# A change to a kernel

A Trainium2 kernel in raw Bass. Each change is traced through the code before it is run; then its result is given, and at the end why.

## The inputs

From the reference program:

~~~python
kernel_name = 'mk_recurrent_d1_jaxref_r4_9cc255'
~~~

The reference program's inputs, by name, type and shape:

~~~text
L0_attn_u: float32 [8, 1024, 256]
L0_attn_D: float32 [256]
L0_attn_Lambda_re: float32 [64]
L0_attn_Lambda_im: float32 [64]
L0_attn_log_dt: float32 [256]
L0_attn_W_re: float32 [256, 64]
L0_attn_W_im: float32 [256, 64]
L0_ffn_w_gate: float32 [704, 256]
L0_ffn_w_up: float32 [704, 256]
L0_ffn_w_down: float32 [256, 704]
~~~

## The kernel

This version passes the check below. Parts that the changes do not touch are left out, as marked.

~~~python
from contextlib import ExitStack
import numpy as np
import concourse.bass as bass
from concourse import mybir
F32 = mybir.dt.float32
F16 = mybir.dt.float16
BF16 = mybir.dt.bfloat16
U32 = mybir.dt.uint32
I32 = mybir.dt.int32
ALU = mybir.AluOpType
ACT = mybir.ActivationFunctionType
AX_X = mybir.AxisListType.X
AX_XY = mybir.AxisListType.XY
RMAX = bass.bass_isa.ReduceOp.max
P = 128
SEQS, LSEQ, H = 8, 1024, 256
NT = SEQS * LSEQ // P
NP = NT // 2
# ... lines 19 to 21 left out
I = 704
BLK = 16
NB = I // BLK
XB = H // BLK
KT = H // P
NC = 2 * (NB + XB)
# ... lines 28 to 35 stand in the diff
SHRINK = 1.0 + 2.0 ** -22
XS = 2.0 ** 11
CS = 2.0 ** 8
MAGIC = 1.5 * 2.0 ** 23
SQ = 0.15625 * 2.0 ** 22
# ... lines 41 to 47 stand in the diff
    def mark(self, ins):
        ins.then_inc(self.sem, 1)
        self.n = self.n + 1
        return ins
    def settle(self, upto=None):
        self.eng.wait_ge(self.sem, self.n if upto is None else upto)
def after(eng, sem, value):
    if not isinstance(value, int) or value > 0:
        eng.wait_ge(sem, value)
def build(nc, u, u_rev, D, Lre, Lim, logdt, Wre, Wim, wg, wu, wd, out):
    kpad = nc.dram_tensor("kpad", (H, 2, 3 * P), F16)
    u_t = u.rearrange("s l h -> (s l) h").rearrange("(t p) h -> p t h", p=P)
    urev = u_rev.rearrange("t p h -> p t h")
    out_t = out.rearrange("s l h -> (s l) h").rearrange("(t p) h -> p t h", p=P)
    with ExitStack() as ctx:
        ctx.enter_context(nc.allow_non_contiguous_dma(reason="a small load of D"))
        def sb(name, shape, dt):
# ... lines 65 to 71 stand in the diff
        wdl = sb("wdl", [P, RT, H], F16)
        id16 = sb("id16", [P, P], F16)
        rstd = sb("rstd", [P, NT], F32)
        nmr = sb("nmr", [P, NT], F32)
        con = sb("con", [P, 8], F32)
        work = sb("work", [P, 14336], F32)
        sm = sb("sm", [P, 864], F32)
# ... lines 79 to 83 left out
        hilo = [carve(2 * I).bitcast(F16).rearrange("p (t c) -> p t c", t=2) for _ in range(2)]
        sg = carve(I)
        hT = [carve(I).bitcast(F16).rearrange("p (c t) -> p c t", c=NC11) for _ in range(2)]
        tpl_words = [carve(4 * 2 * P) for _ in range(2)]
        tpl = [words.bitcast(F16).rearrange("p (r c) -> p r c", c=2 * P) for words in tpl_words]
        LATE = used[0]
        vb = [carve(NC * BLK) for _ in range(2)]
        rbuf = carve(NC * BLK // 2)
        xhl_xT = work[:, used[0]:used[0] + 8 * H]
        xhl_words = carve(4 * H)
        xhl = [xhl_words[:, 2 * H * i:2 * H * (i + 1)].bitcast(F16).rearrange("p (t c) -> p t c", t=2) for i in range(2)]
        xT_words = carve(4 * H)
        xT = [xT_words[:, 2 * H * i:2 * H * (i + 1)].bitcast(F16).rearrange("p (t c k) -> p t c k", t=2, c=4) for i in range(2)]
        xin = [v[:, 2 * I:].rearrange("p (t h) -> p t h", t=2) for v in vb]
        by_blk = [v.rearrange("p (c k) -> p c k", k=BLK) for v in vb]
        d_bf, r_f16 = (rbuf.bitcast(dt).rearrange("p (c k) -> p c k", k=BLK) for dt in (BF16, F16))
# ... lines 100 to 104 left out
        HB, XH = slice(0, 2 * NB), slice(2 * NB, NC)
        bm, s_, rs, fl = (small(NC) for _ in range(4))
        b6 = rs
        shi = small(NC).bitcast(BF16).rearrange("p (c i) -> p c i", i=JI)
        slo = small(NC).bitcast(F16).rearrange("p (c i) -> p c i", i=JI)
# ... lines 110 to 116 stand in the diff
        p_hT2 = ps[:, 0:I].bitcast(F16).rearrange("p (c t) -> p c t", c=NC11)
# ... lines 118 to 129 stand in the diff
        s_wn = sem("s_wn")
        s_d = sem("s_d")
# ... lines 132 to 177 left out
        nm_ok = sem("nm_ok")
        fl_ok = sem("fl_ok")
# ... lines 180 to 186 stand in the diff
        x_r = sem("x_r")
        x_hl = sem("x_hl")
        x_tp = sem("x_tp")
        x_tc = sem("x_tc")
# ... lines 191 to 193 left out
        gu_p = sem("gu_p")
        sg_a = sem("sg_a")
        h_v = sem("h_v")
        v_v = sem("v_v")
        sq_a = sem("sq_a")
        p2_v = sem("p2_v")
# ... lines 200 to 202 left out
        hl_v = sem("hl_v")
        hT_p = sem("hT_p")
# ... lines 205 to 213 stand in the diff
        WW = 2 * RW + 2 * I
        scr, late = [0], [LATE - 1024]
# ... lines 216 to 233 left out
        stt = early[:, 1792:1792 + NT * 6]
        kt = lasting(256)
        kh = lasting(128).bitcast(F16)
        kl = lasting(128).bitcast(F16)
# ... lines 238 to 240 left out
        rn_r = lasting(2 * NT)
# ... lines 242 to 244 left out
        mean, va, sq0, rq = (early[:, 1792 + NT * (6 + i):1792 + NT * (7 + i)] for i in range(4))
        xflat = xh[:, :, :, :, :].rearrange("p q a t c -> p (q a t c)").bitcast(F32)
# ... lines 247 to 268 left out
        def part_of(cols, out, part, width, scale):
            q = r_f16[:, cols, :].rearrange("p (t b) k -> p t (b k)", b=width // BLK)
            o = out[:, :, part * width:(part + 1) * width]
            sc = scale[:, cols, :].rearrange("p c (o i) -> p c o i", o=1)
            return q, o, sc.to_broadcast([P, cols.stop - cols.start, JO, JI])
        def columns(x, ch):
            return slice(0 if ch else 2 * NB, NC if x else 2 * NB)
        def pieces(x, ch):
            c = columns(x, ch)
            if not ch:
                return [c]
            middle = NC // 2 if x else NB
            return [slice(0, middle), slice(middle, c.stop)]
        def pieces_before(it):
            return 2 * it + 1 if not isinstance(it, int) or it > 0 else it + 2
        C_GATE, C_FLOOR, C_DOWN, C_CONV, C_ROUND = range(5)
        w_out = []
        for n in range(8):
            mat, part, k = n // 4, n // 2 % 2, n % 2
            w_out.append((ps[:, 512 * n:512 * n + I // 2].bitcast(F16), wgu[:, part, k, mat * I:mat * I + I]))
        for n in range(5):
            dst, c0, chunks = (wdh, 4 * n, NC11) if n < 3 else (wdl, 4 * (n - 3), RT)
            c = min(4, chunks - c0)
            w_out.append((ps[:, 512 * n:512 * n + 128 * c].bitcast(F16).rearrange("p (c h) -> p c h", h=H),
                          dst[:, c0:c0 + c, :]))
        block = ctx.enter_context(nc.Block())
        NF = NT // 4
# ... lines 296 to 301 stand in the diff
                after(sp, x_r, p - 1)
                sp.dma_start(xin[1 - par], u_t[:, bass.ds(p * 2, 2), :]).then_inc(x_in[par], 16)
            sp.dma_start(dt, bass.AP(logdt.tensor, logdt.offset, [[0, P], [1, H]])).then_inc(s_small, 16)
            for m, w in enumerate((Lre, Lim)):
                dst = (lre, lim)[m]
                for half in range(2):
                    sp.dma_start(dst[64 * half:64 * half + 64, :], w.rearrange("(n o) -> n o", o=1)).then_inc(s_small, 16)
            for m, w in enumerate((Wre, Wim)):
                for half in range(2):
                    sp.dma_start(wn[:, m, :, 64 * half:64 * half + 64],
                                 w.rearrange("(t p) n -> p t n", p=P)).then_inc(s_wn, 16)
            sp.wait_ge(s_const, 2)
            sp.dma_start(dk[0:16, :], D.rearrange("(o g) -> o g", g=16)).then_inc(s_d, 16)
            for m, w in enumerate((wg, wu)):
                base = wraw[:, m * RW:(m + 1) * RW].rearrange("p (t k) -> p t k", k=H)
                sp.dma_start(base[:, 0:RT - 1, :], w[0:(RT - 1) * P, :].rearrange("(t p) k -> p t k", p=P)).then_inc(s_w, 16)
                sp.dma_start(base[0:I - (RT - 1) * P, RT - 1, :], w[(RT - 1) * P:I, :]).then_inc(s_w, 16)
            sp.dma_start(wraw[:, 2 * RW:].rearrange("p (t i) -> p t i", t=2),
                         wd.rearrange("(t p) i -> p t i", p=P)).then_inc(s_w, 16)
            for i in range(4):
                sp.dma_start(gbuf[:, 16 * i:16 * i + 16, :], urev[:, 16 * i:16 * i + 16, :]).then_inc(s_xa[i], 16)
            for p in range(2):
                load_x(p, p)
            sp.wait_ge(k_zero, 1)
            for lo in (0, 2 * P - 1):
                w = P - 1 if lo == 0 else P
                sp.dma_start(kpad.ap()[:, :, lo:lo + w].rearrange("(p a) b i -> p (a b) i", p=P),
                             zero.bitcast(F16).rearrange("p (r i) -> p r i", i=P)[:, :, 0:w]).then_inc(k_pad, 16)
            load_x(2, 0)
            def store_filter():
                sp.wait_ge(k_split, 2)
                for part, src in enumerate((kh, kl)):
                    for a in range(8):
                        sp.dma_start(
                            bass.AP(kpad, part * 3 * P + P - 1 + 16 * a, [[16 * 6 * P, 16], [6 * P, 16], [1, 16]]),
                            src[16 * a:16 * a + 16, :].rearrange("p (g b) -> p g b", b=16)).then_inc(k_dram, 16)
            def load_t(n, par):
# ... lines 339 to 356 stand in the diff
            sp.wait_ge(w_ca, 6)
            load_t(0, 0)
            sp.wait_ge(x_hl, 2 * S_CONV + 4)
            load_t(1, 1)
            with sp.Fori(0, (S_OUT - S_CONV) // 2 - 1) as q:
                for par in range(2):
                    load_x(q * 2 + (S_CONV + par + 3), 1 - par)
                    for k in range(4):
                        load_t(q * 8 + (4 * par + k + 2), k % 2)
            for it in (S_OUT - 2, S_OUT - 1):
# ... lines 367 to 388 stand in the diff
            nc.gpsimd.memset(dk, 0.0).then_inc(s_const, 1)
            for t in (id16[:], id32):
# ... lines 391 to 400 left out
            def tables(it, x, ch):
                cols = columns(x, ch)
                pool.wait_ge(b6_v, it + 1)
# ... lines 404 to 409 stand in the diff
                if ch:
                    own.settle()
                    own.mark(nc.gpsimd.tensor_scalar(ti.bitcast(I32), ei.bitcast(I32), -EXP1, (254 + 11) * EXP1,
                                                     ALU.mult, ALU.add))
                    own.settle()
                    own.mark(nc.gpsimd.tensor_tensor(
                        s_[:, HB].rearrange("p (t b) -> p t b", t=2), b6[:, HB].rearrange("p (t b) -> p t b", t=2),
                        ti.rearrange("p (t o) -> p t o", o=1).to_broadcast([P, 2, NB]), ALU.mult))
                own.settle()
                s2 = s_[:, cols].rearrange("p (c i) -> p c i", i=1).to_broadcast([P, cols.stop - cols.start, JI])
                own.mark(nc.gpsimd.tensor_copy(shi[:, cols, :], s2))
                own.settle()
                nc.gpsimd.tensor_tensor(slo[:, cols, :], s2, shi[:, cols, :], ALU.subtract).then_inc(tb_p, 1)
                if ch:
                    after(pool, gs_a, it - 1)
# ... lines 425 to 444 stand in the diff
                nc.gpsimd.tensor_tensor(q, q, sc, ALU.mult).then_inc(w_v, 1)
            pool.wait_ge(w_max, 1)
# ... lines 447 to 449 left out
            for m in range(2):
                rows = uu[:, 16 + 8 * m:24 + 8 * m, :]
                own.mark(nc.gpsimd.tensor_tensor(rows, rows, wt[:, m, :].rearrange("p (o h) -> p o h", o=1)
                                                 .to_broadcast([P, 8, H]), ALU.mult))
            own.settle()
            nc.gpsimd.tensor_tensor(uu[:, 16:24, :], uu[:, 16:24, :], uu[:, 24:32, :], ALU.add).then_inc(k_aw, 1)
            for n, cols in enumerate((slice(0, RW), slice(2 * RW, WW))):
                pool.wait_ge(w_e, n + 1)
                own.mark(nc.gpsimd.tensor_tensor(wraw[:, cols], we[n], wraw[:, cols], ALU.subtract))
                own.settle()
                nc.gpsimd.tensor_tensor(wraw[:, cols], we[n], wraw[:, cols], ALU.subtract).then_inc(w_rp, 1)
# ... lines 461 to 464 left out
            q, sc = by_block(w_dn, 2 * nbk, WW // BLK)
            nc.gpsimd.tensor_tensor(q, q, sc, ALU.mult).then_inc(w_d, 1)
# ... lines 467 to 473 stand in the diff
                    pool.wait_ge(x_hl, 2 * (it + 3))
# ... lines 475 to 496 stand in the diff
                for t in range(4):
                    tile = gbuf[:, bass.ds(g * 4 + t, 1), :].rearrange("p o h -> p (o h)")
                    ins = nc.scalar.activation(tile, tile, ACT.Identity, scale=rs_c[:, bass.ds(g * 4 + t, 1)],
                                               bias=nm_c[:, bass.ds(g * 4 + t, 1)])
                ins.then_inc(a_xs, 1)
# ... lines 502 to 508 stand in the diff
                    tile = xin[1 - par][:, t, :]
                    ins = nc.scalar.activation(tile, tile, ACT.Identity, scale=rstd[:, bass.ds(p * 2 + t, 1)],
                                               bias=nmr[:, bass.ds(p * 2 + t, 1)])
                ins.then_inc(x_n, 1)
            def x_copy(p, par):
                act.wait_ge(x_tp, p + 1)
                after(act, gu_p, p * 2 - 2)
                nc.scalar.copy(xT[par], p_xT).then_inc(x_tc, 1)
            def h_copy(n, par, src=p_hT):
                act.wait_ge(hT_p, n + 1)
                after(act, dn_p, n - 1)
                nc.scalar.copy(hT[par], src).then_inc(hT_a, 1)
            def silu_gate(m):
                act.wait_ge(gu_p, m + 1)
                after(act, h_v, m)
                nc.scalar.activation(sg, p_gu[:, 0:I], ACT.Silu, scale=con[:, C_GATE:C_GATE + 1]).then_inc(sg_a, 1)
            def silu_out(n, t, par, src=None):
                act.wait_ge(dn_p, n + 1)
# ... lines 527 to 578 stand in the diff
            nc.scalar.activation(dt, dt, ACT.Exp).then_inc(k_exp, 1)
            nc.scalar.activation(lre, lre, ACT.Exp).then_inc(k_exp, 1)
            act.wait_ge(k_log, 1)
            for r in range(8):
                ins = nc.scalar.activation(uu[:, 24 + r, :], ang, ACT.Identity, scale=float(16 * r), bias=phi[:, 2:3])
            ins.then_inc(k_row4, 1)
# ... lines 585 to 588 left out
            for i in range(4):
                act.wait_ge(k_ang, i + 1)
                nc.scalar.activation(uu[:, 8 * i:8 * i + 8, :], uu[:, 8 * i:8 * i + 8, :], ACT.Sin, scale=-6.2831845
                                     ).then_inc(k_sin, 1)
            rows = [(r, r) for r in range(16)] + [(16 + r, 16 * r) for r in range(8)]
            for r, m in rows:
                nc.scalar.activation(kk[:, r, :], lgm, ACT.Exp, scale=float(m)).then_inc(k_sin, 1)
            act.wait_ge(w_v, 2)
            for d, cols in zip(w_d16, W_COLS):
                nc.scalar.activation(d, wraw[:, cols], ACT.Square, scale=float(SQ ** 0.5)).then_inc(w_sq, 1)
            act.wait_ge(w_sq, 3)
            for n, d in enumerate((w_d16[0], w_d16[2])):
# ... lines 601 to 605 left out
                a_scale(2 * n + 1)
            act.wait_ge(ln_ok, 1)
# ... lines 608 to 614 stand in the diff
            act.wait_ge(w_d, 1)
            for k in range(2):
# ... lines 617 to 622 left out
            act.wait_ge(k_pad, 32)
            x_norm(1, 1)
# ... lines 625 to 638 stand in the diff
            act.wait_ge(con_ok, 1)
            with act.Fori(0, (S_OUT - S_CONV) // 2) as q:
                for par in range(2):
                    step(q * 2 + (S_CONV + par), par, True, True, True, True, True, True, cv=True)
            with act.Fori(0, (NP - 4 - S_OUT) // 2) as q:
                for par in range(2):
                    step(q * 2 + (S_OUT + par), par, True, True, True, True, True, True)
            step(NP - 4, 0, True, True, True, True, True, True)
            step(NP - 3, 1, True, True, False, True, True, True)
# ... lines 648 to 653 stand in the diff
                silu_out(NT - 2 + t, t, 1, (None, p_dn2)[t])
        @block.vector
# ... lines 656 to 665 stand in the diff
                    dve.wait_ge(x_n, it + 3)
                if ch:
                    dve.wait_ge(h_v, it * 2)
                own.mark(V.tensor_reduce(bm[:, cols], by_blk[pp][:, cols], AX_X, ALU.max,
                                         apply_absolute_value=True))
                own.settle()
                own.mark(V.scalar_tensor_tensor(s_[:, cols], bm[:, cols], SHRINK / 6.0, fl[:, cols], ALU.mult, ALU.max))
                own.settle()
                own.mark(V.reciprocal(rs[:, cols], s_[:, cols]))
            def scales_and_largest(it, pp, x, ch):
                cols = columns(x, ch)
                if x:
                    dve.wait_ge(x_n, it + 3)
                if ch:
                    dve.wait_ge(h_v, it * 2)
# ... lines 681 to 687 stand in the diff
                    V.tensor_reduce(mt, b6[:, HB].rearrange("p (t b) -> p t b", t=2), AX_X, ALU.max).then_inc(b6_v, 1)
                else:
                    ins.then_inc(b6_v, 1)
                    dve.wait_ge(b6_v, it + 1)
                own.mark(V.reciprocal(rs_p[:, cols], b6[:, cols]))
            def inverse(pp, x, ch, rs=rs):
                own.settle()
                for c in pieces(x, ch):
                    v = by_blk[pp][:, c]
                    sc = rs[:, c].rearrange("p (c k) -> p c k", k=1).to_broadcast([P, c.stop - c.start, BLK])
                    V.tensor_tensor(v, v, sc, ALU.mult).then_inc(v_v, 1)
            def h_largest(it):
                own.settle()
                after(dve, gs_a, it - 1)
                own.mark(V.tensor_reduce(mt, s_[:, HB].rearrange("p (t b) -> p t b", t=2), AX_X, ALU.max))
                own.settle()
                V.tensor_scalar(p2.bitcast(U32), mt.bitcast(U32), EXPONENT, None, ALU.bitwise_and).then_inc(p2_v, 1)
            def h_normalise(it):
                dve.wait_ge(p2_v, it)
# ... lines 707 to 710 left out
            def twice(cols):
                return s_[:, cols].rearrange("p (c i) -> p c i", i=1).to_broadcast([P, cols.stop - cols.start, JI])
            def scale_hi(cols):
                own.settle()
                own.mark(V.tensor_scalar(shi[:, cols, :], twice(cols), XS, None, ALU.mult))
                own.settle()
            def scale_lo(cols):
                own.mark(V.scalar_tensor_tensor(slo[:, cols, :], twice(cols), XS, shi[:, cols, :], ALU.mult, ALU.subtract))
            def round_a(it, pp, n, c):
                dve.wait_ge(sq_a, pieces_before(it) + (n + 1))
                v = by_blk[pp][:, c]
                own.mark(V.scalar_tensor_tensor(v, d_bf[:, c], C0, v, ALU.add, ALU.subtract))
# ... lines 723 to 725 left out
            def x_parts(p, par):
                dve.wait_ge(x_r, p + 1)
                after(dve, x_tp, p - 1)
                for part, scale in enumerate((shi, slo)):
                    q, o, sc = part_of(XH, xhl[par], part, H, scale)
                    V.tensor_tensor(o, q, sc, ALU.mult).then_inc(x_hl, 1)
# ... lines 732 to 743 left out
            def h_parts(p, par, only=(0, 1)):
                own.settle()
                after(dve, hT_p, p * 2 - 2)
                t0, t1 = only[0], only[-1] + 1
                for part, scale in enumerate((shi, slo)):
                    q, o, sc = part_of(slice(NB * t0, NB * t1), hilo[par][:, t0:t1], part, I, scale)
                    ins = V.tensor_tensor(o, q, sc, ALU.mult)
                    own.mark(ins) if part == 0 else ins.then_inc(hl_v, 1)
# ... lines 752 to 754 left out
            V.memset(wraw[64:128, 2 * RW - H:2 * RW], 0.0).then_inc(s_const, 1)
# ... lines 756 to 763 left out
            V.tensor_scalar(ang, dt, lim, float(1.0 / (2.0 * np.pi)), ALU.mult, ALU.mult).then_inc(k_log, 1)
            dve.wait_ge(k_log, 1)
            rows = [(r, r, 0) for r in range(16)] + [(16 + r, 16 * r, 1) for r in range(8)]
            for n, (r, m, k) in enumerate(rows):
                ins = V.tensor_scalar(uu[:, r, :], ang, float(m), phi[:, k:k + 1], ALU.mult, ALU.add)
                if n % 8 == 7:
                    ins.then_inc(k_row, 1)
            for i in range(4):
                dve.wait_ge(k_turn, i + 1)
                turns, angle = kk[:, 8 * i:8 * i + 8, :], uu[:, 8 * i:8 * i + 8, :]
                V.scalar_tensor_tensor(angle, turns, MAGIC, angle, ALU.subtract, ALU.subtract).then_inc(k_ang, 1)
# ... lines 775 to 787 left out
            for m, (a, b) in enumerate(W_MATS):
                ins = V.tensor_reduce(mxi[:, m:m + 1], wbm[:, a:b], AX_X, ALU.max)
                own.mark(ins) if m < 2 else ins.then_inc(w_max, 1)
            dve.wait_ge(k_wn, 1)
            V.tensor_copy(wt, ps[:, 0:512].rearrange("p (m h) -> p m h", m=2)).then_inc(k_wt, 1)
# ... lines 793 to 799 left out
            half = stt.rearrange("p (t s) -> p t s", s=6)
# ... lines 801 to 808 left out
            V.tensor_tensor(va, va, rq, ALU.add).then_inc(v_ok, 1)
# ... lines 810 to 824 left out
            for m, (a, b) in enumerate(W_MATS):
                ins = V.tensor_scalar(wrs[:, a:b], wbm[:, a:b], minv[:, m:m + 1], XS, ALU.mult, ALU.mult)
                own.mark(ins) if m < 2 else ins.then_inc(w_sc, 1)
# ... lines 828 to 842 left out
            V.tensor_scalar(nm_c, rn_r[:, NT:2 * NT], CS, None, ALU.mult).then_inc(nm_ok, 1)
            dve.wait_ge(fl_ok, 1)
            own.mark(V.tensor_copy(rstd[:], ps[:, 0:NT]))
            V.tensor_copy(nmr[:], ps[:, NT:2 * NT]).then_inc(ln_ok, 1)
# ... lines 847 to 859 left out
            V.scalar_tensor_tensor(up, up_d, C0, up, ALU.add, ALU.subtract).then_inc(w_r, 1)
# ... lines 861 to 868 left out
            for i in range(4):
                dve.wait_ge(k_mm, i + 1)
                ins = V.tensor_tensor(
                    ext[:, 1024 * i:1024 * i + 1024].rearrange("p (q h) -> p q h", h=16),
                    ps[:, 1024 * i:1024 * i + 1024].rearrange("p (q h) -> p q h", h=16),
                    mask.rearrange("p (o h) -> p o h", o=1).to_broadcast([P, 64, 16]), ALU.mult)
                ins.then_inc(k_free, 1)
            for m, (lo, src, hi) in enumerate(((gu_lo[0], wraw[:, W_COLS[0]], gu_hi[0]),
# ... lines 877 to 879 left out
                V.tensor_tensor(lo, src, hi, ALU.subtract).then_inc(w_lo, 1)
# ... lines 881 to 893 left out
            def split_filter():
                dve.wait_ge(k_all, 1)
                powers(slice(3, 4))
                own.settle()
                V.tensor_scalar(con[:, C_CONV:C_CONV + 1], mp2[:, 3:4], 1.0 / (XS * CS), None, ALU.mult).then_inc(con_ok, 1)
                own.mark(V.tensor_scalar(kt, kt, minv[:, 3:4], XS, ALU.mult, ALU.mult))
                own.settle()
# ... lines 901 to 907 stand in the diff
                inverse(pp, x, ch, rs_p)
                if gu:
                    h_mult(it * 2, 0, par)
                for n, c in enumerate(parted):
                    round_a(it, pp, n, c)
                last = round_b(pp, cols, own.n)
                dve.wait_ge(tb_p, it + 1)
                if x:
                    last.then_inc(x_r, 1)
                else:
                    own.mark(last)
                if ch:
                    if x:
                        dve.wait_ge(x_r, it + 3)
                    h_parts(it - 1, pp)
# ... lines 923 to 933 stand in the diff
            ktv = kt.rearrange("p (g b) -> p g b", b=16)
            own.mark(V.tensor_reduce(ktv, ext.rearrange("p (g b h) -> p g b h", g=16, h=16), AX_X, ALU.add))
            own.settle()
            own.mark(V.tensor_tensor(ktv[:, :, 0], ktv[:, :, 0], dk, ALU.add))
            own.settle()
# ... lines 939 to 957 stand in the diff
            inverse(1, False, True)
            h_largest(NP)
            own.mark(h_normalise(NP))
            scale_hi(HB)
            scale_lo(HB)
            for t, c in enumerate(pieces(False, True)):
                round_a(NP, 1, t, c)
# ... lines 965 to 979 stand in the diff
            pe.wait_ge(s_wn, 16 * 4)
            pe.wait_ge(k_zero, 1)
            for m in range(2):
                for t in range(2):
                    last = T.transpose(ps[:, 256 * m + 128 * t:256 * m + 128 * t + 128], wn[:, m, t, :], id32)
# ... lines 985 to 987 left out
            T.matmul(ps[:, 0:2 * NT], flip, rn_r, start=True, stop=True).then_inc(fl_ok, 1)
            pe.wait_ge(k_af, 1)
            pe.wait_ge(ln_ok, 1)
            for g in range(16):
                last = T.matmul(ps[:, 256 * g:256 * g + 256],
# ... lines 993 to 996 left out
            for n in range(8):
# ... lines 998 to 1000 left out
                dst = ps[:, 512 * n:512 * n + I // 2].bitcast(F16)
# ... lines 1002 to 1006 left out
            for n in range(5):
# ... lines 1008 to 1011 left out
                dst = ps[:, 512 * n:512 * n + 512].bitcast(F16).rearrange("p (c h) -> p c h", h=H)
# ... lines 1013 to 1018 left out
            def x_transpose(p, par):
                pe.wait_ge(x_hl, p * 2 + 2)
                after(pe, x_tc, p)
                after(pe, hT_a, p * 2 - 5)
# ... lines 1023 to 1025 left out
                last.then_inc(x_tp, 1)
            def gate_up(m, t, par, first):
                if first is not None:
                    pe.wait_ge(x_tc, first)
                after(pe, h_v, m)
                spans = [(0, 512), (512, 1024), (1024, 2 * I)]
                todo = [(0, 0), (0, 1), (1, 0), (1, 1), (2, 0), (3, 0)]
                for n, (c, part) in enumerate(todo):
                    for a, b in spans:
                        last = T.matmul(p_gu[:, a:b], xT[par][:, t, c, :], wgu[:, part, c % 2, a:b],
                                        start=(n == 0), stop=(n == len(todo) - 1))
                last.then_inc(gu_p, 1)
            def h_transpose(n, t, par, dst=p_hT, copied=None):
                after(pe, hT_a, n if dst is p_hT else n - 1)
                if copied is not None:
                    pe.wait_ge(x_tc, copied)
                for c in range(NC11):
                    last = T.transpose(dst[:, c, :], hilo[par][:, t, c * P:c * P + P], id16[:])
                last.then_inc(hT_p, 1)
            def down(n, t, dst=None):
# ... lines 1046 to 1052 stand in the diff
                    last = T.matmul(dst, hT[t][:, c, :], wdl[:, c, :], start=False, stop=(c == RT - 1))
                last.then_inc(dn_p, 1)
            def conv(c8, half):
                pe.wait_ge(t_in[half], c8 * 16 + 16)
# ... lines 1057 to 1063 stand in the diff
                        T.matmul(dst, tpl[half][:, 2 * c + tp, 0:P], col[:, xp, :],
                                 start=(n == 0), stop=False)
                    for n, (tp, xp) in enumerate(((0, 0), (0, 1), (1, 0))):
                        before = col[:, xp, :].rearrange("p (s b) -> p s b", b=BPS)[:, :, 0:BPS - 1]
                        last = T.matmul(dst1, tpl[half][:, 2 * c + tp, P:2 * P], before, start=False, stop=(n == 2))
                last.then_inc(cv_h, 1)
            def step(it, par, x, gu, td, cv=False):
# ... lines 1071 to 1111 stand in the diff
            for t in range(2):
                down(NT - 2 + t, t, (None, p_dn2)[t])
_INS = ["L0_attn_u", "L0_attn_D", "L0_attn_Lambda_re", "L0_attn_Lambda_im", "L0_attn_log_dt", "L0_attn_W_re",
        "L0_attn_W_im", "L0_ffn_w_gate", "L0_ffn_w_up", "L0_ffn_w_down"]
def kernel(**inputs):
# ... lines 1117 to 1121 left out
    rev = np.ascontiguousarray(arrays[u].reshape(NT, P, H)[:, ::-1])
# ... lines 1123 to 1128 left out
    out = nc.dram_tensor("out", (SEQS, LSEQ, H), F32, kind="ExternalOutput").ap()
# ... lines 1130 to 1132 left out
~~~

## The check

Each version is built for the chip and then run in the instruction-level simulator with its race detector on. The run must end, and the outputs must be finite and agree with the reference within bounds. A version can fail by a data race, a semaphore race, a deadlock, NaN or inf, wrong values, a read of memory that it has not written, or a refusal by the build. The simulator fills memory that was never written with NaN and refuses most reads of bytes that still belong to an earlier tile.

## Change 1, to the kernel above

~~~diff
--- before.py
+++ after.py
@@ -28,8 +28,8 @@
 RT = (I + P - 1) // P
 NC11 = 2 * I // P
 JO, JI = 8, 2
-C4 = 4
-NQ = H // C4
+C2 = 2
+NQ = H // C2
 G8 = 8
 EPS = 1e-5
 TINY = 1e-12
@@ -41,7 +41,7 @@
 C0 = 1.375 * 2.0 ** 22
 EXPONENT = 0x7F800000
 EXP1 = 2.0 ** 23
-HALF_Q = H // C4 // 2
+HALF_Q = NQ // 2
 class Steps:
     def __init__(self, eng, sem):
         self.eng, self.sem, self.n = eng, sem, 0
@@ -65,7 +65,7 @@
             return ctx.enter_context(nc.sbuf_tensor(name, shape, dt))
         def sem(name):
             return ctx.enter_context(nc.semaphore(name))
-        xh = sb("xh", [P, NQ, 2, NT, C4], F16)
+        xh = sb("xh", [P, NQ, 2, NT, C2], F16)
         gbuf = sb("gbuf", [P, NT, H], F32)
         wgu = sb("wgu", [P, 2, KT, 2 * I], F16)
         wdh = sb("wdh", [P, NC11, H], F16)
@@ -110,7 +110,6 @@
         mt, p2, ti, ei = small(2), small(2), small(2), small(2)
         gsc = [small(2) for _ in range(2)]
         rs_c, nm_c = small(NT), small(NT)
-        fin = [carved.rearrange("p (t h) -> p t h", t=4) for carved in (xT_words, xhl_words)]
         ps = ctx.enter_context(nc.psum_tensor("ps", [P, 4096], F32))
         p_gu = ps[:, 0:2 * I]
         p_hT = ps[:, 1536:1536 + I].bitcast(F16).rearrange("p (c t) -> p c t", c=NC11)
@@ -118,12 +117,12 @@
         p_dn2 = ps[:, 3072:3072 + H]
         p_dn = ps[:, 2560:3072].rearrange("p (t h) -> p t h", t=2)
         p_cv = ps[:, 3072:3584].rearrange("p (c t) -> p c t", c=G8)
-        rs_p = ps[:, 3584:3584 + NC]
+        rs_p, fl_p = (ps[:, 3584 + NC * i:3584 + NC * i + NC] for i in range(2))
         p_xT = ps[:, 1536:2048].bitcast(F16).rearrange("p (t c k) -> p t c k", t=2, c=4)
         yv = xh[:, :, :, :, :].rearrange("p q a t c -> p (q a t c)").bitcast(F32).rearrange(
             "p (q t c) -> p q t c", q=NQ, t=NT)
-        def by_four(tiles):
-            return tiles.rearrange("p t (q c) -> p t q c", c=C4)
+        def by_two(tiles):
+            return tiles.rearrange("p t (q c) -> p t q c", c=C2)
         def x_part(part, g):
             return xh[:, :, part, bass.ds(g * 4, 4), :].rearrange("p q t c -> p t q c")
         s_small = sem("s_small")
@@ -180,7 +179,6 @@
         ln_ok = sem("ln_ok")
         a_xs = sem("a_xs")
         a_hi = sem("a_hi")
-        a_lv = sem("a_lv")
         a_lp = sem("a_lp")
         x_in = [sem(f"x_in{i}") for i in range(2)]
         x_n = sem("x_n")
@@ -205,9 +203,8 @@
         hT_a = sem("hT_a")
         dn_p = sem("dn_p")
         g_a = sem("g_a")
-        f_in = [sem(f"f_in{i}") for i in range(2)]
+        o_in = sem("o_in")
         f_p = sem("f_p")
-        f_m = [sem(f"f_m{i}") for i in range(2)]
         f_l = sem("f_l")
         f_out = sem("f_out")
         RW = RT * H
@@ -296,6 +293,7 @@
         S_CONV, S_OUT = NP // 4, NP // 4 * 3
         PEEL = 4
         FIRST = (NP - 2 - S_OUT) * 2 + 2
+        LAST = ((4 * FIRST, 4 * FIRST + 4), (4 * FIRST + 4, NT - 1), (NT - 1, NT))
         @block.sync
         def _(sp):
             def load_x(p, par):
@@ -339,18 +337,16 @@
                 after(sp, cv_h, n - 1)
                 sp.dma_start(tpl[par], bass.AP(kpad, n * (4 * 6 * P), [[1, P], [3 * P, 8], [1, 2 * P]])
                              ).then_inc(t_in[par], 16)
-            def final_in(n, par):
-                sp.dma_start(fin[par], u_t[:, bass.ds(n * 4, 4), :]).then_inc(f_in[par], 16)
-            def final_out(n, par):
-                sp.wait_ge(f_m[par], n // 2 * 16 + 16)
-                sp.dma_start(out_t[:, 4 * n:4 * n + 4, :], gbuf[:, 4 * n:4 * n + 4, :]).then_inc(f_out, 16)
+            def copy_input(i):
+                sp.dma_start(out[i:i + 1], u[i:i + 1]).then_inc(o_in, 16)
             for it in range(PEEL):
                 load_x(it + 3, (it + 1) % 2)
-                if it == 1:
+                if it == 2:
                     store_filter()
-            with sp.Fori(0, (S_CONV - PEEL) // 2) as q:
-                for par in range(2):
-                    load_x(q * 2 + (PEEL + par + 3), 1 - par)
+                copy_input(it)
+            for it in range(PEEL, S_CONV):
+                load_x(it + 3, (it + 1) % 2)
+                copy_input(it)
             sp.wait_ge(k_pad, 32)
             sp.wait_ge(k_dram, 16 * 16)
             sp.wait_ge(w_cp, 7)
@@ -367,22 +363,8 @@
                 load_x(it + 3, (it + 1) % 2)
                 for n in range(4 * (it - S_CONV) + 2, min(4 * (it - S_CONV) + 6, H // 4)):
                     load_t(n, n % 2)
-            for it in range(S_OUT, NP - 1):
-                if it + 3 < NP:
-                    load_x(it + 3, (it + 3) % 2)
-                n = 2 * (it - S_OUT)
-                if it == NP - 2:
-                    sp.wait_ge(x_tp, NP)
-                    final_in(FIRST + 1, 1)
-                    sp.wait_ge(gu_p, NT)
-                    final_in(FIRST, 0)
-                for par in range(2):
-                    final_out(n + par, par)
-            for n, (par, t0, t1) in enumerate(((0, 0, 4), (1, 0, 3), (1, 3, 4))):
-                sp.wait_ge(f_l, n + 1)
-                tile = 4 * (FIRST + par)
-                sp.dma_start(out_t[:, tile + t0:tile + t1, :], fin[par][:, t0:t1, :]).then_inc(f_out, 16)
-            sp.wait_ge(f_out, 16 * (FIRST + 3))
+            for it in range(S_OUT, NP - 3):
+                load_x(it + 3, (it + 3) % 2)
         @block.gpsimd
         def _(pool):
             own = Steps(pool, pool_n)
@@ -404,6 +386,7 @@
                 after(pool, hl_v, it - 1)
                 pool.wait_ge(x_hl, it * 2 + 4 if x else 2 * NP)
                 if ch:
+                    after(pool, p2_v, it - 1)
                     own.mark(nc.gpsimd.tensor_scalar(ei.bitcast(I32), mt.bitcast(I32), 1.0 / EXP1, None, ALU.mult))
                 if x:
                     own.mark(nc.gpsimd.tensor_scalar(s_[:, XH], b6[:, XH], XS, None, ALU.mult))
@@ -425,20 +408,17 @@
                     nc.gpsimd.tensor_scalar(p2.bitcast(I32), ei.bitcast(I32), EXP1, None, ALU.mult).then_inc(p2_v, 1)
             def a_low(g):
                 pool.wait_ge(a_hi, g + 1)
-                nc.gpsimd.tensor_tensor(x_part(1, g), by_four(gbuf[:, 4 * g:4 * g + 4, :]), x_part(0, g), ALU.subtract
+                nc.gpsimd.tensor_tensor(x_part(1, g), by_two(gbuf[:, 4 * g:4 * g + 4, :]), x_part(0, g), ALU.subtract
                                         ).then_inc(a_lp, 1)
             def gated(n, half):
                 q0 = HALF_Q * half
                 pool.wait_ge(g_a, n * 4 + 4)
                 pool.wait_ge(cv_e, H // G8 // 2 * (half + 1))
-                gc = by_four(gbuf[:, 4 * n:4 * n + 4, :])[:, :, q0:q0 + HALF_Q, :]
+                gc = by_two(gbuf[:, 4 * n:4 * n + 4, :])[:, :, q0:q0 + HALF_Q, :]
                 yc = yv[:, q0:q0 + HALF_Q, 4 * n:4 * n + 4, :].rearrange("p q t c -> p t q c")
                 nc.gpsimd.tensor_tensor(gc, gc, yc, ALU.mult).then_inc(f_p, 1)
-            def add_input(n, par, products):
-                pool.wait_ge(f_p, products)
-                after(pool, f_m[par], n // 2 * 16)
-                nc.gpsimd.dma_start(gbuf[:, 4 * n:4 * n + 4, :], u_t[:, 4 * n:4 * n + 4, :], accum_op=ALU.add
-                                    ).then_inc(f_m[par], 16)
+            def add_out(t0, t1):
+                nc.gpsimd.dma_start(out_t[:, t0:t1, :], gbuf[:, t0:t1, :], accum_op=ALU.add).then_inc(f_out, 16)
             pool.wait_ge(w_blk, 1)
             for words, b0, b1 in ((w_gu, 0, 2 * nbk), (w_dn, 2 * nbk, WW // BLK)):
                 q, sc = by_block(words, b0, b1)
@@ -467,7 +447,18 @@
             pool.wait_ge(k_max, 1)
             nc.gpsimd.partition_all_reduce(mxo[:, 3:4], mxi[:, 3:4], P, RMAX).then_inc(k_all, 1)
             todo = [(n, half) for half in range(2) for n in range(FIRST)]
-            made = 0
+            made = [0]
+            def some_gated(it, most):
+                ready = [
+                    (n, half) for n, half in todo
+                    if 4 * n + 3 <= it * 2 - 5 and (half == 0 or it >= S_OUT) and (half == 0 or (n, 0) not in todo)]
+                for n, half in sorted(ready, key=lambda job: (-job[1], job[0]))[0:most]:
+                    gated(n, half)
+                    todo.remove((n, half))
+                    made[0] += 1
+                    if half:
+                        pool.wait_ge(f_p, made[0])
+                        add_out(4 * n, 4 * n + 4)
             for it in range(NP):
                 tables(it, it < NP - 2, it >= 1)
                 if it < NP - 2:
@@ -475,22 +466,18 @@
                 else:
                     pool.wait_ge(hl_v, it)
                 if it < S_CONV:
-                    pool.wait_ge(a_lv, it + 1)
                     a_low(it * 2)
-                ready = [] if it < S_CONV + 8 else [
-                    (n, half) for n, half in todo
-                    if 4 * n + 3 <= it * 2 - 5 and (half == 0 or it >= S_OUT) and (half == 0 or (n, 0) not in todo)]
-                for n, half in sorted(ready, key=lambda job: (-job[1], job[0]))[0:2 if it < S_OUT else 3]:
-                    gated(n, half)
-                    todo.remove((n, half))
-                    made += 1
-                    if half:
-                        add_input(n, n % 2, made)
-            for n, half in sorted(todo):
-                gated(n, half)
-                made += 1
-                if half:
-                    add_input(n, n % 2, made)
+                    a_low(it * 2 + 1)
+                if it == S_OUT:
+                    pool.wait_ge(o_in, 16 * SEQS)
+                if it >= S_CONV + 8:
+                    some_gated(it, 2 if it < S_OUT + 2 else 3)
+            some_gated(NP, 2 * FIRST)
+            some_gated(NP, 2 * FIRST)
+            for n, (t0, t1) in enumerate(LAST):
+                pool.wait_ge(f_l, n + 1)
+                add_out(t0, t1)
+            pool.wait_ge(f_out, 16 * (FIRST + len(LAST)))
         @block.scalar
         def _(act):
             def a_scale(g):
@@ -502,7 +489,7 @@
             def a_high(g, count):
                 act.wait_ge(a_xs, count)
                 act.wait_ge(k_max, 1)
-                nc.scalar.activation(x_part(0, g), by_four(gbuf[:, bass.ds(g * 4, 4), :]), ACT.Copy).then_inc(a_hi, 1)
+                nc.scalar.activation(x_part(0, g), by_two(gbuf[:, bass.ds(g * 4, 4), :]), ACT.Copy).then_inc(a_hi, 1)
             def x_norm(p, par):
                 act.wait_ge(x_in[par], (p - par) * 8 + 16)
                 for t in range(2):
@@ -527,52 +514,56 @@
                 nc.scalar.activation(gbuf[:, bass.ds(n, 1), :].rearrange("p o h -> p (o h)"),
                                      p_dn[:, t, :] if src is None else src, ACT.Silu,
                                      scale=gsc[par][:, t:t + 1]).then_inc(g_a, 1)
-            def square(it, pp, x, ch):
-                after(act, hl_v, it - 1)
-                after(act, x_hl, it * 2 + 4 if x else 2 * NP)
-                for n, c in enumerate(pieces(x, ch)):
-                    act.wait_ge(v_v, pieces_before(it) + (n + 1))
-                    nc.scalar.activation(d_bf[:, c], by_blk[pp][:, c], ACT.Square,
-                                         scale=float(SQ ** 0.5)).then_inc(sq_a, 1)
+            def square(it, pp, x, ch, n):
+                if n == 0:
+                    after(act, hl_v, it - 1)
+                    after(act, x_hl, it * 2 + 4 if x else 2 * NP)
+                c = pieces(x, ch)[n]
+                act.wait_ge(v_v, pieces_before(it) + (n + 1))
+                nc.scalar.activation(d_bf[:, c], by_blk[pp][:, c], ACT.Square,
+                                     scale=float(SQ ** 0.5)).then_inc(sq_a, 1)
             def down_scale(p, par):
                 act.wait_ge(p2_v, p + 1)
                 after(act, g_a, p * 2 - 2)
                 nc.scalar.activation(gsc[par], p2, ACT.Copy, scale=con[:, C_DOWN:C_DOWN + 1]).then_inc(gs_a, 1)
             def y_copy(c8):
                 act.wait_ge(cv_h, c8 * 2 + 2)
-                nc.scalar.activation(yv[:, bass.ds(c8 * 2, 2), :, :],
-                                     p_cv.rearrange("p (a c) t -> p a t c", a=2), ACT.Copy,
+                nc.scalar.activation(yv[:, bass.ds(c8 * 4, 4), :, :].rearrange("p q t c -> p q c t"),
+                                     p_cv.rearrange("p (q c) t -> p q c t", c=C2), ACT.Copy,
                                      scale=con[:, C_CONV:C_CONV + 1]).then_inc(cv_e, 1)
-            def step(it, par, x, xt, xn, gu, ch, td, a2=False, cv=False):
+            def step(it, par, x, xt, xn, gu, ch, td, a2=False, cv=False, td1=True):
                 if td:
                     h_copy(it * 2 - 4, 0)
+                    if td1:
+                        if a2:
+                            after(act, a_lp, it * 2 - 4)
+                        silu_out(it * 2 - 5, 1, 1 - par)
                 if a2:
                     a_scale(it * 2)
                 if gu:
                     silu_gate(it * 2)
+                square(it, 1 - par, x, ch, 0)
+                if ch:
+                    square(it, 1 - par, x, ch, 1)
                 if xt:
                     x_copy(it + 1, 1 - par)
-                square(it, 1 - par, x, ch)
-                if ch:
-                    down_scale(it - 1, 1 - par)
                 if xn:
                     x_norm(it + 3, 1 - par)
                 if td:
                     if a2:
-                        act.wait_ge(a_lv, it - 1)
-                        act.wait_ge(a_lp, it - 1)
+                        act.wait_ge(a_lp, it * 2 - 2)
                     silu_out(it * 2 - 4, 0, par)
                 if cv:
                     y_copy(it * 2 - 2 * S_CONV)
+                if gu:
+                    silu_gate(it * 2 + 1)
                 if td:
                     h_copy(it * 2 - 3, 1)
                 if a2:
                     a_high(it * 2, it + (NT // 8 + 1))
                     a_high(it * 2 + 1, it + (NT // 8 + 1))
-                if gu:
-                    silu_gate(it * 2 + 1)
-                if td:
-                    silu_out(it * 2 - 3, 1, par)
+                if ch:
+                    down_scale(it - 1, 1 - par)
                 if cv:
                     y_copy(it * 2 - 2 * S_CONV + 1)
             act.wait_ge(s_small, 16 * 5)
@@ -608,7 +599,7 @@
             x_norm(0, 0)
             for n in range(2, 6):
                 a_scale(2 * n + 1)
-            square(-2, 1, True, False)
+            square(-2, 1, True, False, 0)
             for m in range(2):
                 act.wait_ge(w_g, m + 1)
                 nc.scalar.copy(gu_hi[m], wraw[:, W_COLS[m]]).then_inc(w_h, 1)
@@ -625,14 +616,14 @@
             for n in range(6, 8):
                 a_scale(2 * n + 1)
             weights_out(1, 8)
-            square(-1, 0, True, False)
+            square(-1, 0, True, False, 0)
             weights_out(9, 13)
             x_norm(2, 0)
             act.wait_ge(w_cp, 7)
             act.wait_ge(w_ca, 6)
             x_copy(0, 0)
             for it in range(PEEL):
-                step(it, it % 2, True, True, True, True, it >= 1, it >= 2, a2=True)
+                step(it, it % 2, True, True, True, True, it >= 1, it >= 2, a2=True, td1=it >= 3)
             with act.Fori(0, (S_CONV - PEEL) // 2) as q:
                 for par in range(2):
                     step(q * 2 + (PEEL + par), par, True, True, True, True, True, True, a2=True)
@@ -648,6 +639,7 @@
             step(NP - 2, 0, False, True, False, True, True, True)
             step(NP - 1, 1, False, False, False, True, True, True)
             step(NP, 0, False, False, False, False, True, True)
+            silu_out(NT - 3, 1, 0)
             for t in range(2):
                 h_copy(NT - 2 + t, t, (p_hT, p_hT2)[t])
             for t in range(2):
@@ -656,10 +648,6 @@
         def _(dve):
             own = Steps(dve, dve_n)
             V = nc.vector
-            def a_low(g):
-                dve.wait_ge(a_hi, g + 1)
-                V.tensor_tensor(x_part(1, g), by_four(gbuf[:, bass.ds(g * 4, 4), :]), x_part(0, g), ALU.subtract
-                                ).then_inc(a_lv, 1)
             def scales(it, pp, x, ch):
                 cols = columns(x, ch)
                 if x:
@@ -681,7 +669,7 @@
                 own.mark(V.tensor_reduce(bm[:, cols], by_blk[pp][:, cols], AX_X, ALU.max,
                                          apply_absolute_value=True))
                 own.settle()
-                ins = V.scalar_tensor_tensor(b6[:, cols], bm[:, cols], SHRINK / 6.0, fl[:, cols], ALU.mult, ALU.max)
+                ins = V.scalar_tensor_tensor(b6[:, cols], bm[:, cols], SHRINK / 6.0, fl_p[:, cols], ALU.mult, ALU.max)
                 if ch:
                     own.mark(ins)
                     own.settle()
@@ -901,7 +889,7 @@
                 V.tensor_copy(kh, kt).then_inc(k_split, 1)
                 dve.wait_ge(k_split, 1)
                 V.tensor_tensor(kl, kt, kh, ALU.subtract).then_inc(k_split, 1)
-            def step(it, par, x, gu, ch, a2=False):
+            def step(it, par, x, gu, ch):
                 pp = 1 - par
                 cols, parted = columns(x, ch), pieces(x, ch)
                 scales_and_largest(it, pp, x, ch)
@@ -923,11 +911,11 @@
                 if x:
                     own.settle()
                     x_parts(it + 2, par)
-                if a2:
-                    a_low(it * 2 + 1)
                 if gu:
                     h_mult(it * 2 + 1, 1, par)
             own.mark(V.tensor_scalar(fl[:, HB], fl[:, HB], con[:, C_FLOOR:C_FLOOR + 1], None, ALU.add))
+            own.settle()
+            own.mark(V.tensor_copy(fl_p, fl))
             own.settle()
             dve.wait_ge(k_free, 4)
             dve.wait_ge(s_d, 16)
@@ -939,19 +927,18 @@
             V.tensor_reduce(mxi[:, 3:4], kt, AX_X, ALU.max, apply_absolute_value=True).then_inc(k_max, 1)
             for it in range(PEEL):
                 start = own.n
-                step(it, it % 2, True, True, it >= 1, True)
+                step(it, it % 2, True, True, it >= 1)
                 if it == 1:
                     split_filter()
             per_step = own.n - start
-            def loop(s0, s1, a2):
+            def loop(s0, s1):
                 start = own.n
                 with dve.Fori(0, (s1 - s0) // 2) as q:
                     for par in range(2):
                         own.n = q * (2 * per_step) + (start + par * per_step)
-                        step(q * 2 + (s0 + par), par, True, True, True, a2)
+                        step(q * 2 + (s0 + par), par, True, True, True)
                 own.n = start + per_step * (s1 - s0)
-            loop(PEEL, S_CONV, True)
-            loop(S_CONV, NP - 2, False)
+            loop(PEEL, NP - 2)
             step(NP - 2, 0, False, True, True)
             step(NP - 1, 1, False, True, True)
             scales(NP, 1, False, True)
@@ -965,15 +952,10 @@
                 own.mark(round_b(1, c, own.n))
                 h_parts(NP - 1, 1, (t,))
             dve.wait_ge(cv_e, H // G8)
-            for par, t0, t1 in ((0, 0, 4), (1, 0, 3), (1, 3, 4)):
-                tiles = slice(4 * (FIRST + par) + t0, 4 * (FIRST + par) + t1)
-                dve.wait_ge(g_a, tiles.stop)
-                g4 = gbuf[:, tiles, :]
-                gc = by_four(g4)
-                own.mark(V.tensor_tensor(gc, gc, yv[:, :, tiles, :].rearrange("p q t c -> p t q c"), ALU.mult))
-                own.settle()
-                dve.wait_ge(f_in[par], 16)
-                V.tensor_tensor(fin[par][:, t0:t1, :], fin[par][:, t0:t1, :], g4, ALU.add).then_inc(f_l, 1)
+            for t0, t1 in LAST:
+                dve.wait_ge(g_a, t1)
+                gc = by_two(gbuf[:, t0:t1, :])
+                V.tensor_tensor(gc, gc, yv[:, :, t0:t1, :].rearrange("p q t c -> p t q c"), ALU.mult).then_inc(f_l, 1)
         @block.tensor
         def _(pe):
             T = nc.tensor
@@ -1046,7 +1028,7 @@
                 dst = p_dn[:, t, :] if dst is None else dst
                 pe.wait_ge(hT_a, n + 1)
                 if dst is not p_dn2:
-                    after(pe, g_a, n - 1)
+                    after(pe, g_a, n)
                 for c in range(NC11):
                     T.matmul(dst, hT[t][:, c, :], wdh[:, c, :], start=(c == 0), stop=False)
                 for c in range(RT):
@@ -1057,7 +1039,7 @@
                 if half == 0:
                     after(pe, cv_e, c8)
                 for c in range(4):
-                    col = xh[:, bass.ds(c8 * 2 + half, 1), :, :, c].rearrange("p q a t -> p (q a) t")
+                    col = xh[:, (c8 * 4 + half * 2) + c // 2, :, :, c % 2]
                     dst = p_cv[:, 4 * half + c, :]
                     dst1 = dst.rearrange("p (s b) -> p s b", b=BPS)[:, :, 1:BPS]
                     for n, (tp, xp) in enumerate(((0, 0), (0, 1), (1, 0))):
@@ -1071,41 +1053,31 @@
                 if td:
                     pe.wait_ge(hl_v, it - 1)
                     h_transpose(it * 2 - 4, 0, par)
+                    if it > 2:
+                        down(it * 2 - 5, 1)
                 if gu:
                     gate_up(it * 2, 0, par, it + 1)
                 if x:
                     x_transpose(it + 1, 1 - par)
                 if td:
                     down(it * 2 - 4, 0)
+                if gu:
+                    gate_up(it * 2 + 1, 1, par, None)
                 if cv:
-                    pe.wait_ge(a_lv, NT // 8)
-                    pe.wait_ge(a_lp, NT // 8)
+                    pe.wait_ge(a_lp, NT // 4)
                     conv(it * 2 - 2 * S_CONV, 0)
                     conv(it * 2 - 2 * S_CONV, 1)
                 if td:
                     h_transpose(it * 2 - 3, 1, par, copied=it + 2 if x else None)
-                if gu:
-                    gate_up(it * 2 + 1, 1, par, None)
-                if td:
-                    down(it * 2 - 3, 1)
                 if cv:
                     conv(it * 2 - 2 * S_CONV + 1, 0)
                     conv(it * 2 - 2 * S_CONV + 1, 1)
             x_transpose(0, 0)
-            for it in range(PEEL):
-                step(it, it % 2, True, True, it >= 2)
-            with pe.Fori(0, (S_CONV - PEEL) // 2) as q:
-                for par in range(2):
-                    step(q * 2 + (PEEL + par), par, True, True, True)
-            with pe.Fori(0, (S_OUT - S_CONV) // 8) as q:
-                for k in range(8):
-                    step(q * 8 + (S_CONV + k), k % 2, True, True, True, True)
-            with pe.Fori(0, (NP - 2 - S_OUT) // 2) as q:
-                for par in range(2):
-                    step(q * 2 + (S_OUT + par), par, True, True, True)
-            step(NP - 2, 0, True, True, True)
+            for it in range(NP - 1):
+                step(it, it % 2, True, True, it >= 2, S_CONV <= it < S_OUT)
             step(NP - 1, 1, False, True, True)
             step(NP, 0, False, False, True)
+            down(NT - 3, 1)
             for t in range(2):
                 pe.wait_ge(hl_v, NP + t)
                 h_transpose(NT - 2 + t, t, 1, (p_hT, p_hT2)[t])
~~~

### Trace

1. Hunks in order.
 - Constants, `xh`, `by_two`: layout goes from 4-column to 2-column groups, NQ=128.
 - `fin`, `a_lv`, `f_in`, `f_m` go; `o_in` is new. `fl_p` is placed at ps words 3704..3823, beside `rs_p`.
 - sync: `copy_input(i)` copies u to out for 8 sequences. `store_filter` moves to it==2. The final loads and stores go.
 - gpsimd: waits on `p2_v`, runs both `a_low` groups, and adds gbuf into `out` by accumulating DMA.
 - scalar: `square` is split and moved ahead of `x_copy`. The second silu_out moves to the next step, and `down_scale` goes last.
 - vector: `fl_p` feeds the max, `a_low` goes, and the loops are merged. The tail only multiplies.
 - tensor: down(2it-5) moves to the next step, `down` waits `g_a` n, `col` is reindexed, and the steps are unrolled.

2. Layout. NT=64, NP=32, S_CONV=8, S_OUT=24, NC=120. `xh` holds 128*2*64*2 halves = 65536 bytes per partition, as before. conv(c8, half) reads q = 4*c8+2*half+c//2, and `y_copy` writes q = 4*c8..4*c8+3 only after `cv_h` reaches 2*c8+2. Both y_copy sides are (q, c, t) = (4, 2, 64). The map is consistent.

3. Is `fl_p` overwritten by the weight transposes? `w_out[7]` uses words 3584..3935, which cover it. The copy to `fl_p` precedes step(0), so the x_n wait of 3 there does not protect it. x_parts(1) must stand before that point, because from line 894 to the step loop no printed line makes it and step(it) makes only it+2. Its rounding waits for the `sq_a` of `square(-1, 0, True, False, 0)`. ACT issues that square after `weights_out(1, 8)`, and the Trainium skill gives ScalarE as strict FIFO. Bank 7 is therefore evacuated first, as far as the partly unprinted rounding shows. Afterwards only VectorE touches bank 7. The max takes one PSUM tensor input (`fl_p`) beside SBUF `bm`, which the Trainium skill's PSUM page allows, and `own.settle()` follows the copy.

4. `a_low` on gpsimd. Iteration it does groups 2it and 2it+1, so `a_lp` is 2it+2; after it=7 it is 16 = NT//4, what PE awaits. At ACT step 3, silu_out(1) waits `a_lp` 2, so group 0 is finished. silu_out(2) waits 4. At it=7, silu_out(9) and silu_out(10) wait 10 and 12. Each tile's group is read before it is overwritten.

5. Deadlock around pool. tables(it) follows a_low(2it-1), which needs ACT step it-1 up to `a_high`. That needs gate_up(2it-1), which needs `h_v` 2it-1 from DVE step it-1. Nothing there needs tables(it). down_scale(it-2) needs tables(it-1), already issued. No cycle.

6. gsc and p_dn. down_scale(it-1) at the end of step it writes gsc[1-par], last read by silu_out(2it-5) at its start; the `g_a` wait is 2it-4, exactly that count. The following read in silu_out(2it-2) comes after `dn_p`, which PE gives after `hT_a` of an h_copy issued behind down_scale, so the write is complete. `down` of n waits `g_a` n, so PE does not write bank 5 while silu_out(n-1) reads it. The last trips are down(59), down(60), down(61), then 62 and 63; ACT has the same order.

7. Output. `o_in` reaches 16*8 before any add. FIRST = 6*2+2 = 14, so 14 adds plus 3 from LAST cover tiles 0..63 once. Each waits its product through `f_p` or `f_l`. `f_out` is awaited at 16*17. The accumulates name disjoint bytes of `out` and are issued from gpsimd, as the Trainium skill requires of an accumulating DMA. Closed.

8. ACT reorder and bank 3. `p_xT` is ps words 1536..2047 and `p_hT` is 1536..2239, so they overlap. x_copy(p) reads the former and h_transpose writes the latter. What orders the first h_transpose of PE step it after x_copy(it), issued in ACT step it-1? For it=3 and later, PE step it-1 ran h_transpose(2it-5, ..., copied=it+1), whose `pe.wait_ge(x_tc, copied)` closes it.

9. For it=2 that closure is missing: PE step 1 has td False (`it >= 2`). PE step 1 runs gate_up(2) with `x_tc` 2, x_transpose(2), then gate_up(3) with first None and `h_v` 3. PE step 2 then runs `pe.wait_ge(hl_v, it - 1)`, which is `hl_v` 1, and h_transpose(0, 0, 0). In the latter `after(pe, hT_a, 0)` emits nothing and copied is None. The `x_tc` wait of 3 is in gate_up(4), after the transposes.

10. Does `hl_v` 1 imply x_copy(2)? It comes from h_parts(0) in DVE step 1, behind round_a waits on `sq_a` for square(1)'s two pieces, then `tb_p` 2 and `x_r` 4. In the old ACT step `x_copy(it + 1, 1 - par)` preceded `square(it, ...)`, so `sq_a` carried x_copy(2)'s completion by ACT's FIFO. The new step issues `square(it, 1 - par, x, ch, 0)`, then piece 1, then x_copy(2). `sq_a` now says nothing about it.

11. Other paths to x_copy(2). tables(1) behind `tb_p` waits `b6_v` 2, `x_hl` 6, and counts of 0 for `hl_v`, `p2_v` and `gs_a`. The preceding a_low(0), a_low(1) wait `a_hi` from ACT step 0. DVE step 1's `x_n` 4 is x_norm(3), ACT step 0. h_mult(2), whose body is not printed, precedes h_parts and can rest on silu_gate(2), issued before square. x_parts(3), h_mult(3) and split_filter come after `hl_v` 1. `x_tp` 3 orders the copy after its transposes but not before later ones. No printed line orders the read of words 1536..2047 against h_transpose(0)'s write.

12. Consequence. PE may write bank 3 while or before ScalarE reads `p_xT`. In usual timing the copy would finish during DVE's rounding, so values may well be right, but the pair is unordered, and the Trainium skill makes a TensorE write beside a ScalarE access of one bank a collision. The fourth x_copy, `x_copy(3)`, and later ones stay guarded by step 8.

13. Weighing. Layout, counts, adds and `fl_p` close, the last with a partly unseen rounding. The fault met first is the lost ordering at PE step 2 between x_copy(2) and h_transpose(0) in bank 3. The forecast is a data race report, with some doubt from the unprinted helper lines.

Verdict before the run: it fails with a data race (chance of passing: 24 in 100).

### Result

The version failed with a data race.

~~~text
PsumBankConflict: PSUM bank conflict (core 0): PE WRITE(ps) and the earlier Activation READ(ps) both use PSUM bank 3, partitions 0-31, and nothing orders them: the earlier instruction is Activation instruction #119 and engine PE is only synchronized with Activation instructions through #118.
Prior Instruction I-1152 : ACT TensorCopy wait:S[gu_p]>=2 out=[dt.float16@work_set+25600:[[28672, 128], [1, 1024]]] in=[dt.float16@ps_set+3072:[[8192, 128], [1, 1024]]]  update:S[x_tc]++1
Current Instruction I-3123 :  PE Matmult wait:S[hl_v]>=1 out=[dt.float16@ps_set+3072:[[8192, 128], [1, 128]]] in=[dt.float16@id16_set:[[128, 128], [1, 128]], dt.float16@work_set:[[28672, 128], [1, 128]]] start_tensor_calc=True stop_tensor_calc=True is_transpose=True tile_size=(128, 128) tile_position=(0, 0) 
~~~

## Trying a fix

Steps 8 to 11 found this. The message's Activation #119, raising `x_tc`, is `x_copy(2)`, and the PE transpose with `hl_v` at least 1 is `h_transpose(0, 0, 0)`. The repair has to supply an `x_tc` wait of 3 before that transpose.

~~~diff
--- before.py
+++ after.py
@@ -1053,5 +1053,5 @@
                 if td:
                     pe.wait_ge(hl_v, it - 1)
-                    h_transpose(it * 2 - 4, 0, par)
+                    h_transpose(it * 2 - 4, 0, par, copied=it + 1 if gu else None)
                     if it > 2:
                         down(it * 2 - 5, 1)
~~~

At PE step 2 the wait is `x_tc` 3, the count that `x_copy(2)` raises. Later steps wait for no more than `gate_up` awaits moments afterwards. ACT step it-1 needs only PE work of steps up to it-1 to reach `x_copy(it)`, so no cycle arises; step NP, where `gu` is False, adds no wait. The report comes early in the run, so a later fault in the unrolled steps or the accumulating adds could still show. Chance of passing: 80 in 100.

The patched version passed the check.

The run confirms that the added `x_tc` wait orders the pair and that no further report follows; the patched version was not run on a chip. The patch cures the fault. Only step 2 gains order, since PE step it-1 already awaited `x_tc` it+1 from it=3. What it rules out is the unordered pair itself, which the kernel before the change ruled out too. The try says that the repair has to supply an `x_tc` wait of 3, but that wait is not the only repair. Issuing `x_copy` before `square` again would also restore the order, by the code and not by a run, but it takes back a line of the change.

## Why change 1 failed

The deciding rule is on the Trainium skill's PSUM page: two engines that access one bank and quadrant need an order between them, and an actual overlap is a `PSUM_COLLISION` that can give wrong data. A chip is exposed too; whether timing makes the two overlap is not run. Before the change, ACT issued `x_copy` ahead of `square` in each step, so the wait on `sq_a` inside `round_a` carried the copy's completion through to `hl_v`.

The trace in hindsight. Steps 9 to 11 decided it: they name the copy, the transpose and the path lost through `sq_a`, with step 8 giving the bank. The message has the copy, the transpose and the bank; the lost path is read from the code. Step 1 is wrong that `down_scale` goes last: it moves behind the `a_high` calls, but in the steps with `cv` the second `y_copy` still follows it, which does not touch the cause. Step 3 rested on unprinted lines for the place of x_parts(1), and step 11 on the unprinted body of `h_mult`. The result settles the latter: nothing hidden orders the pair. The pass of the patched version leaves the `fl_p` placement, the accumulating output and the `g_a` n wait standing in the simulator.

To carry over. When an instruction is moved behind another on an in-order engine, list every wait elsewhere that relied on the later one's semaphore to cover it. Check the first trips separately, where conditional calls and zero-count waits emit no guard.
